# A change to a kernel

A Trainium2 kernel in raw Bass. Each change is traced through the code before it is run; then its result is given, and at the end why.

## The inputs

From the reference program:

~~~python
kernel_name = 'mk_flamingo_gated_d2_seqx_r8_d456e7'
~~~

The reference program's inputs, by name, type and shape:

~~~text
x: float32 [16, 64, 512]
ctx_4096: float32 [16, 64, 512]
g_xattn: float32 [2]
g_ffn: float32 [2]
L0_xattn_Wq: float32 [64, 64]
L0_xattn_bq: float32 [64]
L0_xattn_Wk: float32 [64, 64]
L0_xattn_bk: float32 [64]
L0_xattn_Wv: float32 [64, 64]
L0_xattn_bv: float32 [64]
L0_ffn_gate: float32 [8, 16]
L0_ffn_kernel: float32 [512, 512]
L0_ffn_bias: float32 [512]
L0_ffn_lora_A: float32 [16, 32, 512]
L0_ffn_lora_B: float32 [16, 512, 32]
L0_ffn_lora_A_shared: float32 [32, 512]
L0_ffn_lora_B_shared: float32 [512, 32]
L1_xattn_Wq: float32 [64, 64]
L1_xattn_bq: float32 [64]
L1_xattn_Wk: float32 [64, 64]
L1_xattn_bk: float32 [64]
L1_xattn_Wv: float32 [64, 64]
L1_xattn_bv: float32 [64]
L1_xattn_Wo: float32 [64, 64]
L1_xattn_bo: float32 [64]
L1_ffn_quantized_weights: int8 [512, 512]
L1_ffn_scale_values: float32 [4096, 1]
L1_ffn_bias: float32 [512]
~~~

## The kernel

This version passes the check below. Parts that the changes do not touch are left out, as marked.

~~~python
from contextlib import ExitStack
import concourse.bass as bass
from concourse import mybir
F32 = mybir.dt.float32
F32R = mybir.dt.float32r
I8 = mybir.dt.int8
I32 = mybir.dt.int32
ALU = mybir.AluOpType
ACT = mybir.ActivationFunctionType
AX = mybir.AxisListType
P = 128
C = 64
T = 512
NB = 16
PAIRS = NB * C // P
KC = T // P
H = 8
E = T // H
NL, R = 16, 32
QB_ = 64
EPS = 1e-5
Q1 = C + 1
def flamingo_two_layers(nc, a, out):
    with ExitStack() as ctx:
        def sb(name, shape, dt=F32):
            return ctx.enter_context(nc.sbuf_tensor(name, shape, dt))
        def ps(name, shape):
            return ctx.enter_context(nc.psum_tensor(name, shape, F32))
        def sem(name):
            return ctx.enter_context(nc.semaphore(name))
        scores = [ps("scores0", [P, 2, T]), ps("scores1", [P, 2, T])]
        bank_a = ps("bank_a", [P, T])
        bank_b = ps("bank_b", [P, T])
        gen = ps("gen", [P, 2, T])
        g6, g7 = gen[:, 0, :], gen[:, 1, :]
# ... lines 36 to 45 left out
        m_lo = sb("m_lo", [C, Q1], F32R)
        qk_bias = sb("qk_bias", [Q1, 1])
        diag = sb("diag", [P, 5, P])
        diag_t = sb("diag_t", [P, 5, P])
# ... lines 50 to 83 left out
        b1_row = sb("b1_row", [P, T])
        x_ln = sb("x_ln", [P, T])
        x_res = sb("x_res", [P, T])
        ctx2 = sb("ctx2", [P, 2, T])
        ca = sb("ca", [Q1, 2, T], F32R)
        cb = sb("cb", [P, 2, T], F32R)
        qa = sb("qa", [Q1, 2, T], F32R)
        qb = sb("qb", [P, 2, T], F32R)
        neg_max = sb("neg_max", [P, 2, KC])
        prob = sb("prob", [P, 2, KC, T])
        half = sb("half", [P, 2, T])
        prob_sum = sb("prob_sum", [P, 2, T])
        v0 = sb("v0", [P, KC, P])
        numer = sb("numer", [P, T])
        denom = sb("denom", [P, T])
        recip = sb("recip", [P, T])
        att = numer
# ... lines 101 to 135 left out
        pool_const = sem("pool_const")
# ... lines 137 to 174 left out
        ca_done = sem("ca_done")
        cb_hi_done = sem("cb_hi_done")
        cb_lo_done = sem("cb_lo_done")
        qk_ready = sem("qk_ready")
        qa_done = sem("qa_done")
        qb_hi_done = sem("qb_hi_done")
        qb_lo_done = sem("qb_lo_done")
        nat_ready = sem("nat_ready")
# ... lines 183 to 186 left out
        exp_done = sem("exp_done")
        v0_ready = sem("v0_ready")
        v0_done = sem("v0_done")
        num_ready = sem("num_ready")
        numer_done = sem("numer_done")
        half_done = sem("half_done")
        sum_done = sem("sum_done")
        den_ready = sem("den_ready")
        denom_done = sem("denom_done")
        recip_done = sem("recip_done")
        att_done = sem("att_done")
# ... lines 198 to 236 left out
        def rows_of(dram, p):
            return dram[bass.ds(p * P, P), :]
        def whole(ap):
            return ap.rearrange("p a b -> p (a b)")
        def tail_ffn1(p):
            return (scores[0][:, 0, :], scores[0][:, 1, :], scores[1][:, 0, :])[p - PAIRS + 3]
        block = ctx.enter_context(nc.Block())
        def passed(eng):
            eng.sem_inc(waits_passed, 1)
        def run(eng, before, step):
            before()
            step(0, True, False, False, False)
            step(1, True, True, False, False)
            step(2, True, True, True, False)
            with eng.Fori(3, PAIRS - 1) as t:
                step(t, True, True, True, True)
            step(PAIRS - 1, True, True, True, True, last=True)
            step(PAIRS, False, True, True, False)
            step(PAIRS + 1, False, False, True, False)
        @block.sync
        def _(sp):
            def load_ctx2(p):
                for k in range(2):
                    sp.dma_start(ctx2[C * k:C * k + C],
                                 rows_of(c_rows, p).rearrange("(b c) t -> c b t", b=2)).then_inc(ctx2_in, 16)
            def store(p):
                sp.wait_ge(x4_done, p + 1)
                sp.dma_start(rows_of(o_rows, p), x4[:]).then_inc(stored, 16)
            def before():
                sp.sem_inc(stored, 16)
                load_ctx2(0)
                sp.dma_start(x_ln[:], rows_of(x_rows, 0)).then_inc(x_ln_in, 16)
                sp.dma_start(gates[:, 0:2], a["g_xattn"].partition_broadcast(P)).then_inc(w_gates, 16)
                sp.dma_start(gates[:, 2:4], a["g_ffn"].partition_broadcast(P)).then_inc(w_gates, 16)
                for k in range(2):
                    half = slice(C * k, C * k + C)
                    sp.dma_start(diag[half, V0, half], a["L0_xattn_Wv"]).then_inc(w_v0, 16)
                    sp.dma_start(bv0_col[half, :], a["L0_xattn_bv"].unsqueeze(1)).then_inc(w_v0, 16)
                sp.dma_start(gate_t[:], a["L0_ffn_gate"].rearrange("b n -> n b"), allow_slow_non_contiguous=True).then_inc(w_lora_a, 16)
                sp.dma_start(lora_a[:], a["L0_ffn_lora_A"].rearrange("(c n) r i -> (n r) c i", n=4)).then_inc(w_lora_a, 16)
                sp.dma_start(share_a[:], a["L0_ffn_lora_A_shared"]).then_inc(w_lora_a, 16)
                for n, name in ((WK, "L1_xattn_Wk"), (WV, "L1_xattn_Wv"), (WQ, "L1_xattn_Wq"), (WO, "L1_xattn_Wo")):
                    for k in range(2):
                        half = slice(C * k, C * k + C)
                        sp.dma_start(diag[half, n, half], a[name]).then_inc(w_attn1, 16)
                for dst, name in ((bq1_row, "L1_xattn_bq"), (bk1_row, "L1_xattn_bk")):
                    sp.dma_start(dst[:], a[name].unsqueeze(0).unsqueeze(0).broadcast_to([P, 2, C])).then_inc(w_attn1, 16)
                for dst, name in ((bv1_col, "L1_xattn_bv"), (bo_col, "L1_xattn_bo")):
                    for k in range(2):
                        sp.dma_start(dst[C * k:C * k + C, :], a[name].unsqueeze(1)).then_inc(w_attn1, 16)
                sp.dma_start(x_res[:], rows_of(x_rows, 0)).then_inc(x_res_in, 16)
                sp.dma_start(q_words[:], a["L1_ffn_quantized_weights"].rearrange("(k p) i -> p k i", p=P)).then_inc(w_ffn1, 16)
                sp.dma_start(q_scale[:], a["L1_ffn_scale_values"].rearrange("(k p j) u -> p k (j u)", p=P, k=KC)).then_inc(w_ffn1, 16)
                sp.dma_start(b1_row[:], a["L1_ffn_bias"].partition_broadcast(P)).then_inc(w_ffn1, 16)
                sp.dma_start(share_b[:], a["L0_ffn_lora_B_shared"].rearrange("(k p) r -> p k r", p=P)).then_inc(w_lora_b, 16)
                sp.dma_start(lora_b[:], a["L0_ffn_lora_B"].rearrange("n (a o) r -> (n a) o r", a=PAIRS)).then_inc(w_lora_b, 16)
                sp.dma_start(low_b[C:Q1], a["L0_ffn_bias"].unsqueeze(0).unsqueeze(0).broadcast_to([1, PAIRS, T])).then_inc(w_lora_b, 16)
                sp.dma_start(kern[:], a["L0_ffn_kernel"].rearrange("(k p) o -> p k o", p=P)).then_inc(w_kern, 16)
            def step(t, A, B, Cc, D, last=False):
                if A:
                    if B:
                        sp.wait_ge(v1_ready, t)
                    sp.dma_start(ctx1[:], rows_of(c_rows, t)).then_inc(ctx1_in, 16)
                if A and not last:
                    sp.wait_ge(ln_done[0], t + 1)
                    sp.dma_start(x_ln[:], rows_of(x_rows, t + 1)).then_inc(x_ln_in, 16)
                if A and B:
                    sp.wait_ge(x1_done, t)
                    sp.dma_start(x_res[:], rows_of(x_rows, t)).then_inc(x_res_in, 16)
                if D:
                    store(t - 3)
                if B and not A:
                    store(PAIRS - 3)
                    store(PAIRS - 2)
                if Cc and not B:
                    store(PAIRS - 1)
                if A and not last:
                    sp.wait_ge(cb_lo_done, t + 1)
                    sp.wait_ge(ca_done, t + 1)
                    sp.wait_ge(cb_hi_done, t + 1)
                    load_ctx2(t + 1)
            run(sp, before, step)
            sp.wait_ge(stored, 16 * (PAIRS + 1))
        @block.scalar
        def _(act):
            def before():
                for k in range(2):
                    act.dma_start(wq_twice[:, k, :], a["L0_xattn_Wq"]).then_inc(w_m, 16)
                act.dma_start(wk_bk[:, 0:C], a["L0_xattn_Wk"]).then_inc(w_m, 16)
                act.dma_start(wk_bk[:, C:Q1], a["L0_xattn_bk"].unsqueeze(1)).then_inc(w_m, 16)
                act.dma_start(bq0[:], a["L0_xattn_bq"].unsqueeze(1)).then_inc(w_m, 16)
                split_ctx(0)
                act.wait_ge(w_gates, 16 * N_GATES)
                nc.scalar.activation(tg[:], gates[:], ACT.Tanh).then_inc(tg_done, 1)
            def effective_a(k):
                act.wait_ge(ae_ready, k + 1)
                nc.scalar.activation(ae_hi[:, :, k, :], gen[:, k % 2, 0:PAIRS * R].rearrange("p (b r) -> p b r", b=PAIRS),
                                     ACT.Copy).then_inc(ae_hi_done, 1)
            def shared_a():
                act.wait_ge(sh_ready, 1)
                nc.scalar.activation(low_a_hi[:, :, R:2 * R], g6[:, 0:P].rearrange("p (k r) -> p k r", k=KC),
                                     ACT.Copy).then_inc(ae_hi_done, 1)
            def turned_w1(k):
                act.wait_ge(w1_ready, k + 1)
                nc.scalar.activation(w1_hi[:, k, :], gen[:, k % 2, :], ACT.Copy).then_inc(w1_hi_done, 1)
            def effective_b(q):
                act.wait_ge(be_ready, 1)
                nc.scalar.activation(low_b[0:R].rearrange("r b (a m q) -> r (b a) m q", a=PAIRS, q=4)[:, :, :, q],
                                     gen[R * q:R * q + R].rearrange("r g (m x) -> r x (g m)", x=C),
                                     ACT.Copy).then_inc(be_done, 1)
            def split_ctx(p):
                act.wait_ge(ctx2_in, p * 32 + 32)
                if not (isinstance(p, int) and p == 0):
                    act.wait_ge(tr_ready, p * 4)
                nc.scalar.activation(cb[:], ctx2[:], ACT.Copy).then_inc(cb_hi_done, 1)
                nc.scalar.activation(ca[0:C], ctx2[0:C], ACT.Copy).then_inc(ca_done, 1)
            def exponentials(t, b, g):
                act.wait_ge(tr_ready, t * 4 + (2 * b + g + 1))
                nc.scalar.activation(prob[:, b, 2 * g:2 * g + 2, :], scores[g][:], ACT.Exp).then_inc(exp_done, 1)
            def step(t, A, B, Cc, D, last=False):
                first = isinstance(t, int) and t == 0
                if A:
                    for b in range(2):
                        act.wait_ge(qk_ready, t * 2 + (b + 1))
                        if isinstance(t, int) and t == 0:
                            act.wait_ge(m_done, 2)
                        nc.scalar.activation(qa[:, b, :], (bank_a, bank_b)[b][0:Q1, :], ACT.Identity,
                                             bias=qk_bias[:]).then_inc(qa_done, 1)
                if B:
                    act.wait_ge(xt_ready, t)
                    nc.scalar.activation(whole(xt_hi[:]), g6, ACT.Copy).then_inc(xt_hi_done, 1)
                if A:
                    for b in range(2):
                        act.wait_ge(qa_done, t * 2 + (b + 1))
                        nc.scalar.activation(qb[C:P, b, :], qa[0:C, b, :].bitcast(F32), ACT.Copy).then_inc(qb_hi_done, 1)
                if D:
                    act.wait_ge(f1_ready, t - 2)
                    nc.scalar.activation(ffn1_gated[:], g7, ACT.Copy, scale=tg[:, GF1:GF1 + 1]).then_inc(gated_done, 1)
                if B:
                    act.wait_ge(low_ready, t)
                    nc.scalar.activation(low[0:C, :], g7[0:C, 0:P], ACT.Copy).then_inc(low_done, 1)
                if first:
                    effective_a(0)
                if A:
                    exponentials(t, 0, 0)
                    act.wait_ge(v0_ready, t + 1)
                    nc.scalar.activation(whole(v0[:]), bank_a[:], ACT.Copy).then_inc(v0_done, 1)
                if first:
                    effective_a(1)
                if A:
                    exponentials(t, 0, 1)
                if Cc:
                    act.wait_ge(yt_ready, t - 1)
                    nc.scalar.activation(whole(yt_hi[:]), g7, ACT.Copy).then_inc(yt_hi_done, 1)
                if A:
                    exponentials(t, 1, 0)
                    exponentials(t, 1, 1)
                if first:
                    effective_a(2)
                    act.wait_ge(w_kern, 16)
                    nc.scalar.activation(kern_hi[:], kern[:], ACT.Copy).then_inc(kern_hi_done, 1)
                    effective_a(3)
                    shared_a()
                if A and not last:
                    split_ctx(t + 1)
                if B:
                    act.wait_ge(shift_done, t)
                    nc.scalar.activation(prob1[:], shifted[:], ACT.Exp, scale=float(E) ** -0.5).then_inc(p1_done, 1)
                if A:
                    act.wait_ge(num_ready, t + 1)
                    nc.scalar.activation(numer[:], bank_a[:], ACT.Copy).then_inc(numer_done, 1)
                    act.wait_ge(den_ready, t + 1)
                    nc.scalar.activation(denom[:], bank_b[:], ACT.Copy).then_inc(denom_done, 1)
                if B:
                    act.wait_ge(pt_ready, t)
                    pt = gen[0:E].rearrange("e g (h d) -> e (g h) d", d=P)
                    for b in range(2):
                        nc.scalar.activation(prob1t[C * b:C * b + C], pt[:, :, C * b:C * b + C],
                                             ACT.Copy).then_inc(pt_done, 1)
                    act.wait_ge(o1_ready, t)
                    nc.scalar.activation(heads[:], g6, ACT.Copy).then_inc(heads_done, 1)
                if A:
                    if first:
                        act.wait_ge(sh_done, 1)
                        nc.scalar.activation(low_b[R:2 * R, PAIRS // 2:],
                                             share_bt[R:2 * R, :].unsqueeze(1).broadcast_to([R, PAIRS // 2, T]),
                                             ACT.Copy).then_inc(low_b_done, 1)
                        effective_b(2)
                        effective_b(3)
# ... lines 426 to 433 left out
        def _(pe):
            mm = nc.tensor.matmul
            def before():
                pe.wait_ge(w_m, 16 * N_M)
                mm(bank_a[:, 0:Q1], whole(wq_twice[:]), wk_bk[:], start=True, stop=True).then_inc(m_ready, 1)
                mm(bank_b[0:Q1, 0:1], wk_bk[:], bq0[:], start=True, stop=True).then_inc(m_ready, 1)
            def gate_and_wv0():
                pe.wait_ge(w_lora_a, 16 * N_LORA_A)
# ... lines 442 to 449 left out
            def turn_diag():
                pe.wait_ge(w_attn1, 16 * N_ATTN1)
                for n in (WQ, WK, WV, WO):
                    last = nc.tensor.transpose(g7[:, (n - 1) * P:n * P], diag[:, n, :], ident[:])
                last.then_inc(diag_ready, 1)
            def effective_a(k):
                if k == 0:
                    pe.wait_ge(mix_done, 2)
                    pe.wait_ge(diag_done, 1)
                elif k == 1:
                    pe.wait_ge(diag_done, 5)
                else:
                    pe.wait_ge(ae_lo_done, k - 1)
                for c in range(KC):
                    last = mm(gen[:, k % 2, 0:PAIRS * R], lora_a[:, c, k * P:k * P + P],
                              mix_a[:, c * PAIRS:(c + 1) * PAIRS, :].rearrange("p b r -> p (b r)"),
                              start=(c == 0), stop=(c == KC - 1))
                last.then_inc(ae_ready, 1)
            def shared():
                pe.wait_ge(ae_lo_done, 3)
                for k in range(KC):
                    last = nc.tensor.transpose(g6[:, k * R:k * R + R], share_a[:, k * P:k * P + P], ident[0:R, 0:R])
                last.then_inc(sh_ready, 1)
                pe.wait_ge(w_lora_b, 16 * N_LORA_B)
                pe.wait_ge(ae_lo_done, 4)
                for k in range(KC):
                    last = nc.tensor.transpose(g7[0:R, k * P:k * P + P], share_b[:, k, :], ident[:])
                last.then_inc(sh_ready, 1)
            def turn_w1(k):
                pe.wait_ge(w1_deq_done, KC)
                if k < 2:
                    pe.wait_ge(be_done, 4)
                else:
                    pe.wait_ge(w1_lo_done, k - 1)
                for o in range(KC):
                    last = nc.tensor.transpose(gen[:, k % 2, o * P:o * P + P], w1_deq[:, o, k * P:k * P + P], ident[:])
                last.then_inc(w1_ready, 1)
            def effective_b():
                pe.wait_ge(ae_lo_done, 5)
                pe.wait_ge(sh_done, 1)
                for o in range(C):
                    q, m = o % 4, o // 4
                    last = mm(gen[R * q:R * q + R, m // 8, (m % 8) * C:(m % 8) * C + C], lora_b[:, o, :],
                              whole(mix_b[:]), start=True, stop=True)
                last.then_inc(be_ready, 1)
            def make_qk(t):
                pe.wait_ge(cb_lo_done, t + 1)
                pe.wait_ge(ca_done, t + 1)
                if isinstance(t, int) and t == 0:
                    pe.wait_ge(m_done, 3)
                else:
                    pe.wait_ge(numer_done, t)
                    pe.wait_ge(denom_done, t)
                for b in range(2):
                    to = (bank_a, bank_b)[b][0:Q1, :]
                    mm(to, m_hi[:], cb[:, b, :], start=True, stop=False)
                    mm(to, m_lo[:], ca[0:C, b, :], start=False, stop=True).then_inc(qk_ready, 1)
            def natural(t, b, g):
                pe.wait_ge(qa_done, t * 2 + (b + 1))
                if b == 0 and not (isinstance(t, int) and t == 0):
                    if g == 0:
                        pe.wait_ge(k1_done, t)
# ... lines 512 to 516 left out
                for j in range(2):
                    c = 2 * g + j
                    last = mm(scores[g][:, j, :], qa[:, b, c * P:c * P + P], ca[:, b, :], start=True, stop=True)
                last.then_inc(nat_ready, 1)
            def max_rows(t, b):
                pe.wait_ge(max_done, t * 4 + (2 * b + 2))
                if b == 0:
                    pe.wait_ge(qb_lo_done, t * 2 + 2)
                else:
                    pe.wait_ge(row_done, t * 2 + 1)
                for c in range(KC):
                    last = nc.tensor.transpose(bank_b[0:1, c * P:c * P + P], neg_max[:, b, c:c + 1], ident[:])
                last.then_inc(row_ready, 1)
            def transposed(t, b, g):
                pe.wait_ge(row_done, t * 2 + (b + 1))
                pe.wait_ge(qb_lo_done, t * 2 + (b + 1))
                pe.wait_ge(qb_hi_done, t * 2 + (b + 1))
                if b == 0:
                    pe.wait_ge(max_done, t * 4 + (g + 3))
                else:
                    pe.wait_ge(exp_done, t * 4 + (g + 1))
                for j in range(2):
                    c = 2 * g + j
                    mm(scores[g][:, j, :], ca[:, b, c * P:c * P + P], qa[:, b, :], start=True, stop=False)
                    last = mm(scores[g][:, j, :], cb[:, b, c * P:c * P + P], qb[:, b, :], start=False, stop=True)
                last.then_inc(tr_ready, 1)
            def make_v0(t):
                pe.wait_ge(ln_done[0], t + 1)
                pe.wait_ge(qb_lo_done, t * 2 + 1)
                for c in range(KC):
                    last = mm(bank_a[:, c * P:c * P + P], norm[0][:, c * P:c * P + P], diag_t[:, V0, :],
                              start=True, stop=True)
                last.then_inc(v0_ready, 1)
            def numerator(t, chunks):
                pe.wait_ge(v0_done, t + 1)
                for c in chunks:
                    if c % 2 == 0:
                        pe.wait_ge(exp_done, t * 4 + (3 + c // 2))
                    for b in range(2):
                        last = mm(bank_a[C * b:C * b + C, :], v0[:, c, C * b:C * b + C], prob[:, b, c, :],
                                  start=(c == 0), stop=(c == KC - 1))
                return last
            def denominator(t):
                pe.wait_ge(sum_done, t * 2 + 2)
                pe.wait_ge(row_done, t * 2 + 2)
                for b in range(2):
                    last = mm(bank_b[C * b:C * b + C, :], ones[:], prob_sum[:, b, :], start=True, stop=True)
                last.then_inc(den_ready, 1)
            def make_k1(t):
                pe.wait_ge(ctx1_in, t * 16 + 16)
                pe.wait_ge(exp_done, t * 4 + 3)
                for c in range(KC):
                    last = mm(scores[0][:, 0, c * P:c * P + P], ctx1[:, c * P:c * P + P], diag_t[:, WK, :], start=True, stop=True)
                last.then_inc(k1_ready, 1)
            def make_v1(t):
                mm(scores[0][:, 1, :], diag_t[:, WV, :], ctx1[:], start=True, stop=True).then_inc(v1_ready, 1)
# ... lines 573 to 601 left out
            def make_q1(t):
                pe.wait_ge(ln_done[2], t)
                for c in range(KC):
                    last = mm(g6[:, c * P:c * P + P], norm[2][:, c * P:c * P + P], diag_t[:, WQ, :], start=True, stop=True)
                last.then_inc(q1_ready, 1)
# ... lines 607 to 620 left out
            def turn_probs(t):
                pe.wait_ge(pn_done, t)
                passed(pe)
                for n in range(H):
                    last = nc.tensor.transpose(gen[0:E, n // 4, (n % 4) * P:(n % 4) * P + P], prob1[:, n, :], ident[:])
                last.then_inc(pt_ready, 1)
# ... lines 627 to 636 left out
            def project(t, bank):
                pe.wait_ge(heads_done, t - 1)
                mm(bank, diag_t[:, WO, :], heads[:], start=True, stop=True).then_inc(wo_ready, 1)
            def turn_y(t, A, B):
                pe.wait_ge(ln_done[3], t - 1)
                if B and not A:
                    pe.wait_ge(low_done, t)
                for c in range(KC):
                    last = nc.tensor.transpose(g7[:, c * P:c * P + P], norm[3][:, c * P:c * P + P], ident[:])
                last.then_inc(yt_ready, 1)
            def ffn1(p, bank, chunks):
                pe.wait_ge(yt_lo_done, p + 1)
                for c in chunks:
                    for n, (x, w) in enumerate(((yt_hi, w1_hi), (yt_hi, w1_lo), (yt_lo, w1_hi))):
                        last = mm(bank, x[:, c, :], w[:, c, :], start=(c == 0 and n == 0), stop=(c == KC - 1 and n == 2))
                return last
            def step(t, A, B, Cc, D, last=False):
# ... lines 654 to 656 left out
                if D:
                    ffn1(t - 3, g7, range(KC // 2))
                if B and not A:
                    pe.wait_ge(k1_done, PAIRS)
                    pe.wait_ge(v1_done, PAIRS)
                    ffn1(PAIRS - 3, tail_ffn1(PAIRS - 3), range(KC // 2))
                if B:
                    turn_x(t, Cc)
                if Cc and not A:
                    project(t, scores[1][:, 1, :])
                if A:
# ... lines 668 to 687 left out
                if B:
                    ffn0(t)
                if B and not A:
                    ffn1(PAIRS - 3, tail_ffn1(PAIRS - 3), range(KC // 2, KC)).then_inc(f1_ready, 1)
                if A:
# ... lines 693 to 697 left out
                if A:
                    transposed(t, 0, 1)
                if Cc and not B:
                    ffn1(PAIRS - 2, tail_ffn1(PAIRS - 2), [3]).then_inc(f1_ready, 1)
                if Cc:
# ... lines 703 to 706 left out
                    transposed(t, 1, 0)
                    transposed(t, 1, 1)
                if first:
                    effective_a(2)
                if B:
                    head_scores(t, Cc)
                if B and not A:
                    pe.wait_ge(v1_done, PAIRS)
                    ffn1(PAIRS - 2, tail_ffn1(PAIRS - 2), [0, 1])
                if A:
                    numerator(t, [0, 1])
                if first:
                    effective_a(3)
                if A:
                    numerator(t, [2, 3]).then_inc(num_ready, 1)
                if first:
                    shared()
                if A:
                    denominator(t)
                if first:
                    effective_b()
                if B:
                    turn_probs(t)
                if A:
                    make_k1(t)
                    make_v1(t)
                if B and not A:
                    ffn1(PAIRS - 2, tail_ffn1(PAIRS - 2), [2])
                if B:
                    head_values(t)
                if Cc and not B:
                    ffn1(PAIRS - 1, tail_ffn1(PAIRS - 1), range(KC)).then_inc(f1_ready, 1)
                if first:
                    for k in range(KC):
                        turn_w1(k)
            run(pe, before, step)
        @block.vector
        def _(dve):
            v = nc.vector
            def ln_stats(i, src, count):
                v.bn_stats(stats[i][:], src[:]).then_inc(bn_done[i], 1)
                dve.wait_ge(bn_done[i], count)
                passed(dve)
                v.bn_aggr(mean_var[i][:], stats[i][:]).then_inc(mv_done[i], 1)
            def ln_apply(i, src, count):
                dve.wait_ge(rstd_done[i], count)
                v.tensor_scalar(norm[i][:], src[:], mean_var[i][:, 0:1], rstd[i][:], ALU.subtract,
                                ALU.mult).then_inc(ln_done[i], 1)
            def split_ctx_low(p):
                dve.wait_ge(cb_hi_done, p + 1)
                v.tensor_tensor(cb[C:P], ctx2[C:P], cb[C:P].bitcast(F32), ALU.subtract).then_inc(cb_lo_done, 1)
            def before():
                v.memset(diag[0:C, :, C:P], 0.0)
                v.memset(diag[C:P, :, 0:C], 0.0)
                v.memset(ca[C:Q1].bitcast(F32), 1.0)
                v.memset(low[C:Q1, :], 1.0).then_inc(dve_const, 1)
                dve.wait_ge(pool_const, 2)
                v.tensor_reduce(eq_r[:], ident[:].rearrange("p (q r) -> p r q", q=4), AX.X, ALU.add).then_inc(gate_done, 1)
                v.tensor_reduce(eq_o[:], ident[:].rearrange("p (n o) -> p o n", n=NL), AX.X, ALU.add).then_inc(gate_done, 1)
                dve.wait_ge(m_ready, 1)
                v.tensor_copy(m_hi[:], bank_a[:, 0:Q1]).then_inc(m_hi_done, 1)
                dve.wait_ge(m_ready, 2)
                v.tensor_copy(qk_bias[:], bank_b[0:Q1, 0:1]).then_inc(m_done, 1)
                dve.wait_ge(m_hi_done, 1)
                v.tensor_tensor(m_lo[:], bank_a[0:C, 0:Q1], m_hi[0:C, :].bitcast(F32), ALU.subtract).then_inc(m_done, 2)
                split_ctx_low(0)
                dve.wait_ge(x_ln_in, 16)
                ln_stats(0, x_ln, 1)
                ln_apply(0, x_ln, 1)
            def gate_and_wv0():
                dve.wait_ge(tg_done, 1)
                dve.wait_ge(gate_ready, 1)
                v.tensor_scalar(diag_t[:, V0, :], g6[:, P:2 * P], tg[:, GX0:GX0 + 1], None, ALU.mult).then_inc(diag_done, 1)
                v.tensor_scalar(bv0_col[:], bv0_col[:], tg[:, GX0:GX0 + 1], None, ALU.mult).then_inc(row_bias_done, 1)
                v.tensor_copy(gate_p[:], g6[:, 0:5 * PAIRS]).then_inc(gate_done, 1)
                dve.wait_ge(gate_done, 3)
                v.tensor_tensor(mix_a[:], gate_p[:, 0:KC * PAIRS].unsqueeze(2).broadcast_to([P, KC * PAIRS, R]),
                                eq_r[:].unsqueeze(1).broadcast_to([P, KC * PAIRS, R]), ALU.mult).then_inc(mix_done, 1)
                v.tensor_tensor(mix_b[:], gate_p[:, KC * PAIRS:].unsqueeze(2).broadcast_to([P, PAIRS, PAIRS]),
                                eq_o[:].unsqueeze(1).broadcast_to([P, PAIRS, PAIRS]), ALU.mult).then_inc(mix_done, 1)
            def turned_diag():
                dve.wait_ge(diag_ready, 1)
                for n in (WQ, WK, WV):
                    v.tensor_copy(diag_t[:, n, :], g7[:, (n - 1) * P:n * P]).then_inc(diag_done, 1)
                v.tensor_scalar(diag_t[:, WO, :], g7[:, (WO - 1) * P:WO * P], tg[:, GX1:GX1 + 1], None,
                                ALU.mult).then_inc(diag_done, 1)
                v.tensor_scalar(bo_col[:], bo_col[:], tg[:, GX1:GX1 + 1], None, ALU.mult).then_inc(row_bias_done, 1)
            def effective_a(k):
                dve.wait_ge(ae_hi_done, k + 1)
                v.tensor_tensor(ae_lo[:, :, k, :], gen[:, k % 2, 0:PAIRS * R].rearrange("p (b r) -> p b r", b=PAIRS),
                                ae_hi[:, :, k, :].bitcast(F32), ALU.subtract).then_inc(ae_lo_done, 1)
            def shared():
                dve.wait_ge(ae_hi_done, KC + 1)
                v.tensor_tensor(low_a_lo[:, :, R:2 * R], g6[:, 0:P].rearrange("p (k r) -> p k r", k=KC),
                                low_a_hi[:, :, R:2 * R].bitcast(F32), ALU.subtract).then_inc(ae_lo_done, 1)
                dve.wait_ge(sh_ready, 2)
                v.tensor_copy(share_bt[R:2 * R, :], g7[0:R, :]).then_inc(sh_done, 1)
            def spread_shared_b():
                dve.wait_ge(sh_done, 1)
                v.tensor_copy(low_b[R:2 * R, 0:PAIRS // 2],
                              share_bt[R:2 * R, :].unsqueeze(1).broadcast_to([R, PAIRS // 2, T])).then_inc(low_b_done, 1)
            def dequantise_w1():
                dve.wait_ge(w_ffn1, 16 * N_FFN1)
                for k in range(KC):
                    v.tensor_tensor(w1_deq[:, k, :].rearrange("p (j i) -> p j i", i=QB_),
                                    q8[:, k, :].rearrange("p (j i) -> p j i", i=QB_),
                                    q_scale[:, k, :].unsqueeze(2).broadcast_to([P, T // QB_, QB_]), ALU.mult).then_inc(w1_deq_done, 1)
                v.tensor_scalar(b1_row[:], b1_row[:], tg[:, GF1:GF1 + 1], None, ALU.mult).then_inc(b1_done, 1)
            def turned_w1(k):
                dve.wait_ge(w1_hi_done, k + 1)
                v.tensor_tensor(w1_lo[:, k, :], gen[:, k % 2, :], w1_hi[:, k, :].bitcast(F32),
                                ALU.subtract).then_inc(w1_lo_done, 1)
            def effective_b(q):
                dve.wait_ge(be_ready, 1)
                v.tensor_copy(low_b[0:R].rearrange("r b (a m q) -> r (b a) m q", a=PAIRS, q=4)[:, :, :, q],
                              gen[R * q:R * q + R].rearrange("r g (m x) -> r x (g m)", x=C)).then_inc(be_done, 1)
            def output_projected(t, bank, again):
                dve.wait_ge(wo_ready, t - 1)
                if again:
                    dve.wait_ge(x3b_done, t - 2)
                v.scalar_tensor_tensor(out=x3[:], in0=bank, scalar=bo_col[:], in1=x2[:], op0=ALU.add,
                                       op1=ALU.add).then_inc(x3_done, 1)
            def finish(p):
                dve.wait_ge(x3b_done, p + 1)
                dve.wait_ge(stored, 16 * (p + 1))
                dve.wait_ge(f1_ready, p + 1)
                v.scalar_tensor_tensor(out=x4[:], in0=tail_ffn1(p), scalar=tg[:, GF1:GF1 + 1], in1=x3b[:],
                                       op0=ALU.mult, op1=ALU.add).then_inc(x4_done, 1)
            def maximum(t, b, g):
                dve.wait_ge(nat_ready, t * 4 + (2 * b + g + 1))
                v.tensor_reduce(neg_max[:, b, 2 * g:2 * g + 2], scores[g][:], AX.X, ALU.max,
                                negate=True).then_inc(max_done, 1)
            def shift_row(t, b):
                dve.wait_ge(row_ready, t * 2 + (b + 1))
                v.tensor_tensor(qa[C:Q1, b, :], bank_b[0:1, :], qa[C:Q1, b, :].bitcast(F32), ALU.add).then_inc(row_done, 1)
            def step(t, A, B, Cc, D, last=False):
                first = isinstance(t, int) and t == 0
                if A:
                    for b in range(2):
                        dve.wait_ge(qa_done, t * 2 + (b + 1))
                        v.scalar_tensor_tensor(out=qb[0:C, b, :], in0=(bank_a, bank_b)[b][0:C, :], scalar=qk_bias[0:C, :],
                                               in1=qa[0:C, b, :].bitcast(F32), op0=ALU.add, op1=ALU.subtract).then_inc(qb_lo_done, 1)
                if B:
                    dve.wait_ge(xt_hi_done, t)
                    v.tensor_tensor(whole(xt_lo[:]), g6, whole(xt_hi[:]).bitcast(F32), ALU.subtract).then_inc(xt_lo_done, 1)
                if A:
                    maximum(t, 0, 0)
                    maximum(t, 0, 1)
                if first:
                    gate_and_wv0()
                if A:
                    maximum(t, 1, 0)
                    shift_row(t, 0)
                if Cc:
                    output_projected(t, g7 if A else scores[1][:, 1, :], D or not A)
                if A:
                    maximum(t, 1, 1)
# ... lines 864 to 869 left out
                if B:
                    dve.wait_ge(f0_ready, t)
                    v.scalar_tensor_tensor(out=x2[:], in0=g6, scalar=tg[:, GF0:GF0 + 1], in1=x1[:], op0=ALU.mult,
                                           op1=ALU.add).then_inc(x2_done, 1)
                    dve.wait_ge(x2_done, t)
                    ln_stats(2, x2, t)
                if Cc and not B:
                    finish(PAIRS - 2)
                if Cc:
                    ln_apply(3, x3, t - 1)
                if A:
                    shift_row(t, 1)
                if first:
                    effective_a(1)
                if B:
                    ln_apply(2, x2, t)
                if B and not A:
                    finish(PAIRS - 3)
                if B:
                    dve.wait_ge(q1_ready, t)
                    v.tensor_tensor(q1t[:], g6.rearrange("p (k m) -> p k m", k=KC),
                                    whole(bq1_row[:]).unsqueeze(1).broadcast_to([P, KC, P]), ALU.add).then_inc(q1_done, 1)
                if Cc:
                    dve.wait_ge(yt_hi_done, t - 1)
                    v.tensor_tensor(whole(yt_lo[:]), g7, whole(yt_hi[:]).bitcast(F32), ALU.subtract).then_inc(yt_lo_done, 1)
                if A and not last:
                    dve.wait_ge(x_ln_in, t * 16 + 32)
                    ln_stats(0, x_ln, t + 2)
                if B:
                    dve.wait_ge(s1_ready, t)
                    s1 = gen[:, :, 0:H // 2 * E].rearrange("p g (h e) -> p g h e", e=E)
                    v.tensor_reduce(head_max[:].rearrange("p (g h) -> p g h", g=2), s1, AX.X, ALU.max).then_inc(hmax_done, 1)
                    dve.wait_ge(hmax_done, t)
                    v.tensor_tensor(shifted[:].rearrange("p (g h) e -> p g h e", g=2), s1,
                                    head_max[:].rearrange("p (g h) -> p g h", g=2).unsqueeze(3).broadcast_to([P, 2, H // 2, E]),
                                    ALU.subtract).then_inc(shift_done, 1)
                if A and not last:
                    dve.wait_ge(v0_ready, t + 1)
                    ln_apply(0, x_ln, t + 2)
                if first:
                    dequantise_w1()
                    effective_a(2)
                    effective_a(3)
                    shared()
                if A and not last:
                    split_ctx_low(t + 1)
                if B:
                    dve.wait_ge(p1_done, t)
                    v.tensor_reduce(head_sum[:], prob1[:], AX.X, ALU.add).then_inc(hsum_done, 1)
                    dve.wait_ge(hsum_done, t)
                    v.reciprocal(head_rec[:], head_sum[:]).then_inc(hrec_done, 1)
                    dve.wait_ge(hrec_done, t)
                    v.tensor_tensor(prob1[:], prob1[:], head_rec[:].unsqueeze(2).broadcast_to([P, H, E]),
                                    ALU.mult).then_inc(pn_done, 1)
                if Cc and not B:
                    finish(PAIRS - 1)
                if A:
                    if first:
                        spread_shared_b()
                        effective_b(0)
                        effective_b(1)
                    dve.wait_ge(denom_done, t + 1)
                    v.reciprocal(recip[:], denom[:]).then_inc(recip_done, 1)
                    dve.wait_ge(recip_done, t + 1)
                    dve.wait_ge(numer_done, t + 1)
                    v.tensor_tensor(att[:], numer[:], recip[:], ALU.mult).then_inc(att_done, 1)
                    dve.wait_ge(att_done, t + 1)
                    dve.wait_ge(x_res_in, t * 16 + 16)
                    if isinstance(t, int) and t == 0:
                        dve.wait_ge(row_bias_done, 1)
                    v.scalar_tensor_tensor(out=x1[:], in0=att[:], scalar=bv0_col[:], in1=x_res[:],
                                           op0=ALU.add, op1=ALU.add).then_inc(x1_done, 1)
                    dve.wait_ge(x1_done, t + 1)
                    ln_stats(1, x1, t + 1)
                    if first:
                        turned_w1(0)
                        turned_w1(1)
                    dve.wait_ge(k1_ready, t + 1)
                    v.tensor_tensor(k1t[:], scores[0][:, 0, :].rearrange("p (k m) -> p k m", k=KC),
                                    whole(bk1_row[:]).unsqueeze(1).broadcast_to([P, KC, P]), ALU.add).then_inc(k1_done, 1)
                    ln_apply(1, x1, t + 1)
                if first:
                    turned_w1(2)
                    turned_w1(3)
            run(dve, before, step)
        @block.gpsimd
        def _(pool):
            g = nc.gpsimd
            def ln_rstd(i, count):
                pool.wait_ge(mv_done[i], count)
                passed(pool)
                g.tensor_scalar(var_eps[i][:], mean_var[i][:, 1:2], EPS, 1.0, ALU.add, ALU.mult).then_inc(eps_done[i], 1)
                pool.wait_ge(eps_done[i], count)
                g.tensor_tensor(rstd[i][:], var_eps[i][:], neg_half[:], ALU.pow).then_inc(rstd_done[i], 1)
            def add_pair(t, b, k):
                if k == 0 and not (b == 0 and isinstance(t, int) and t == 0):
                    pool.wait_ge(sum_done, t * 2 + b)
                pool.wait_ge(exp_done, t * 4 + (2 * b + k + 1))
                g.tensor_tensor(half[:, k, :], prob[:, b, 2 * k, :], prob[:, b, 2 * k + 1, :], ALU.add).then_inc(half_done, 1)
            def add_pairs(t, b):
                pool.wait_ge(half_done, t * 4 + (2 * b + 2))
                g.tensor_tensor(prob_sum[:, b, :], half[:, 0, :], half[:, 1, :], ALU.add).then_inc(sum_done, 1)
            def before():
                g.memset(neg_half[:], -0.5)
                g.memset(ones[:], 1.0)
                g.memset(low_a_hi[:, :, 2 * R:].bitcast(F32), 0.0)
                g.memset(low_a_lo[:, :, 2 * R:].bitcast(F32), 0.0)
                g.memset(sel_a[:], 0.0).then_inc(pool_zero, 1)
                g.memset(sel_b[:], 0.0).then_inc(pool_zero, 1)
                g.memset(ident[:], 0.0).then_inc(pool_zero, 1)
                pool.wait_ge(pool_zero, 3)
                g.affine_select(out=ident[:], in_=ident[:], compare_op=ALU.not_equal, fill=1.0, base=0,
                                pattern=[[-1, P]], channel_multiplier=1).then_inc(pool_const, 1)
                g.affine_select(out=sel_a[:], in_=sel_a[:], compare_op=ALU.not_equal, fill=1.0, base=0,
                                pattern=[[-4, KC], [-1, 4], [0, R]], channel_multiplier=1)
                g.affine_select(out=sel_b[:], in_=sel_b[:], compare_op=ALU.not_equal, fill=1.0, base=0,
                                pattern=[[-1, NL], [0, PAIRS]], channel_multiplier=1).then_inc(pool_const, 1)
                ln_rstd(0, 1)
            def step(t, A, B, Cc, D, last=False):
                first = isinstance(t, int) and t == 0
                if B:
                    if isinstance(t, int) and t == 1:
                        pool.wait_ge(ae_lo_done, 5)
                        pool.wait_ge(ae_hi_done, 5)
                    else:
                        pool.wait_ge(low_ready, t - 1)
                    for full, part in ((ae_hi, low_a_hi), (ae_lo, low_a_lo)):
                        g.tensor_copy(part[:, :, 0:R],
                                      full[:].rearrange("p b k r -> p (b k r)")[:, bass.ds((t - 1) * KC * R, KC * R)]
                                      .rearrange("p (k r) -> p k r", k=KC).bitcast(F32)).then_inc(low_a_done, 1)
                if D:
                    pool.wait_ge(x3b_done, t - 2)
                    pool.wait_ge(gated_done, t - 2)
                    pool.wait_ge(stored, t * 16 - 32)
                    g.tensor_tensor(x4[:], ffn1_gated[:], x3b[:], ALU.add).then_inc(x4_done, 1)
                if Cc:
                    ln_rstd(3, t - 1)
                if B:
                    ln_rstd(2, t)
                if A:
                    add_pair(t, 0, 0)
                    add_pair(t, 0, 1)
                    add_pairs(t, 0)
                    add_pair(t, 1, 0)
                if A and not last:
                    ln_rstd(0, t + 2)
                if A:
                    add_pair(t, 1, 1)
                    add_pairs(t, 1)
                if Cc:
                    if isinstance(t, int) and t == 2:
                        pool.wait_ge(b1_done, 1)
                    if not A:
                        pool.wait_ge(x4_done, t - 2)
                    g.tensor_tensor(x3b[:], x3[:], b1_row[:], ALU.add).then_inc(x3b_done, 1)
                if first:
                    pool.wait_ge(kern_hi_done, 1)
                    g.tensor_tensor(kern_lo[:], kern[:], kern_hi[:].bitcast(F32), ALU.subtract).then_inc(kern_lo_done, 1)
                if A:
                    ln_rstd(1, t + 1)
            run(pool, before, step)
_INS = ["x", "ctx_4096", "g_xattn", "g_ffn", "L0_xattn_Wq", "L0_xattn_bq", "L0_xattn_Wk", "L0_xattn_bk",
        "L0_xattn_Wv", "L0_xattn_bv", "L0_ffn_gate", "L0_ffn_kernel", "L0_ffn_bias", "L0_ffn_lora_A",
        "L0_ffn_lora_B", "L0_ffn_lora_A_shared", "L0_ffn_lora_B_shared", "L1_xattn_Wq", "L1_xattn_bq",
        "L1_xattn_Wk", "L1_xattn_bk", "L1_xattn_Wv", "L1_xattn_bv", "L1_xattn_Wo", "L1_xattn_bo",
        "L1_ffn_quantized_weights", "L1_ffn_scale_values", "L1_ffn_bias"]
def kernel(**inputs):
    import numpy as _np
    import concourse.bacc as _bacc
    from concourse import mybir as _mybir
    from concourse.bass_utils import run_bass_kernel_spmd as _run
    nc = _bacc.Bacc("TRN2", target_bir_lowering=False, num_devices=1)
    arrays, args = {}, {}
    for name in _INS:
        arr = _np.ascontiguousarray(inputs[name])
# ... lines 1045 to 1047 left out
        args[name] = nc.dram_tensor(f"in_{name}", arr.shape, _mybir.dt.from_np(arr.dtype), kind="ExternalInput").ap()
    out = nc.dram_tensor("out_x", (NB, C, T), _mybir.dt.float32, kind="ExternalOutput").ap()
# ... lines 1050 to 1053 left out
~~~

## The check

Each version is built for the chip and then run in the instruction-level simulator with its race detector on. The run must end, and the outputs must be finite and agree with the reference within bounds. A version can fail by a data race, a semaphore race, a deadlock, NaN or inf, wrong values, a read of memory that it has not written, or a refusal by the build. The simulator fills memory that was never written with NaN and refuses most reads of bytes that still belong to an earlier tile.

## Change 1, to the kernel above

~~~diff
--- before.py
+++ after.py
@@ -325,7 +325,8 @@
                 act.dma_start(wk_bk[:, 0:C], a["L0_xattn_Wk"]).then_inc(w_m, 16)
                 act.dma_start(wk_bk[:, C:Q1], a["L0_xattn_bk"].unsqueeze(1)).then_inc(w_m, 16)
                 act.dma_start(bq0[:], a["L0_xattn_bq"].unsqueeze(1)).then_inc(w_m, 16)
-                split_ctx(0)
+                split_ctx_b(0)
+                split_ctx_a(0)
                 act.wait_ge(w_gates, 16 * N_GATES)
                 nc.scalar.activation(tg[:], gates[:], ACT.Tanh).then_inc(tg_done, 1)
             def effective_a(k):
@@ -344,11 +345,12 @@
                 nc.scalar.activation(low_b[0:R].rearrange("r b (a m q) -> r (b a) m q", a=PAIRS, q=4)[:, :, :, q],
                                      gen[R * q:R * q + R].rearrange("r g (m x) -> r x (g m)", x=C),
                                      ACT.Copy).then_inc(be_done, 1)
-            def split_ctx(p):
+            def split_ctx_b(p):
                 act.wait_ge(ctx2_in, p * 32 + 32)
                 if not (isinstance(p, int) and p == 0):
                     act.wait_ge(tr_ready, p * 4)
                 nc.scalar.activation(cb[:], ctx2[:], ACT.Copy).then_inc(cb_hi_done, 1)
+            def split_ctx_a(p):
                 nc.scalar.activation(ca[0:C], ctx2[0:C], ACT.Copy).then_inc(ca_done, 1)
             def exponentials(t, b, g):
                 act.wait_ge(tr_ready, t * 4 + (2 * b + g + 1))
@@ -398,15 +400,17 @@
                     effective_a(3)
                     shared_a()
                 if A and not last:
-                    split_ctx(t + 1)
+                    split_ctx_b(t + 1)
                 if B:
                     act.wait_ge(shift_done, t)
                     nc.scalar.activation(prob1[:], shifted[:], ACT.Exp, scale=float(E) ** -0.5).then_inc(p1_done, 1)
                 if A:
+                    act.wait_ge(den_ready, t + 1)
+                    nc.scalar.activation(denom[:], bank_b[:], ACT.Copy).then_inc(denom_done, 1)
+                    if not last:
+                        split_ctx_a(t + 1)
                     act.wait_ge(num_ready, t + 1)
                     nc.scalar.activation(numer[:], bank_a[:], ACT.Copy).then_inc(numer_done, 1)
-                    act.wait_ge(den_ready, t + 1)
-                    nc.scalar.activation(denom[:], bank_b[:], ACT.Copy).then_inc(denom_done, 1)
                 if B:
                     act.wait_ge(pt_ready, t)
                     pt = gen[0:E].rearrange("e g (h d) -> e (g h) d", d=P)
@@ -718,11 +722,10 @@
                 if first:
                     effective_a(3)
                 if A:
+                    denominator(t)
                     numerator(t, [2, 3]).then_inc(num_ready, 1)
                 if first:
                     shared()
-                if A:
-                    denominator(t)
                 if first:
                     effective_b()
                 if B:
@@ -752,9 +755,9 @@
                 dve.wait_ge(rstd_done[i], count)
                 v.tensor_scalar(norm[i][:], src[:], mean_var[i][:, 0:1], rstd[i][:], ALU.subtract,
                                 ALU.mult).then_inc(ln_done[i], 1)
-            def split_ctx_low(p):
-                dve.wait_ge(cb_hi_done, p + 1)
-                v.tensor_tensor(cb[C:P], ctx2[C:P], cb[C:P].bitcast(F32), ALU.subtract).then_inc(cb_lo_done, 1)
+            def add_pairs(t, b):
+                dve.wait_ge(half_done, t * 4 + (2 * b + 2))
+                v.tensor_tensor(prob_sum[:, b, :], half[:, 0, :], half[:, 1, :], ALU.add).then_inc(sum_done, 1)
             def before():
                 v.memset(diag[0:C, :, C:P], 0.0)
                 v.memset(diag[C:P, :, 0:C], 0.0)
@@ -769,7 +772,6 @@
                 v.tensor_copy(qk_bias[:], bank_b[0:Q1, 0:1]).then_inc(m_done, 1)
                 dve.wait_ge(m_hi_done, 1)
                 v.tensor_tensor(m_lo[:], bank_a[0:C, 0:Q1], m_hi[0:C, :].bitcast(F32), ALU.subtract).then_inc(m_done, 2)
-                split_ctx_low(0)
                 dve.wait_ge(x_ln_in, 16)
                 ln_stats(0, x_ln, 1)
                 ln_apply(0, x_ln, 1)
@@ -895,6 +897,8 @@
                 if A and not last:
                     dve.wait_ge(x_ln_in, t * 16 + 32)
                     ln_stats(0, x_ln, t + 2)
+                if A:
+                    add_pairs(t, 0)
                 if B:
                     dve.wait_ge(s1_ready, t)
                     s1 = gen[:, :, 0:H // 2 * E].rearrange("p g (h e) -> p g h e", e=E)
@@ -903,16 +907,13 @@
                     v.tensor_tensor(shifted[:].rearrange("p (g h) e -> p g h e", g=2), s1,
                                     head_max[:].rearrange("p (g h) -> p g h", g=2).unsqueeze(3).broadcast_to([P, 2, H // 2, E]),
                                     ALU.subtract).then_inc(shift_done, 1)
-                if A and not last:
-                    dve.wait_ge(v0_ready, t + 1)
-                    ln_apply(0, x_ln, t + 2)
+                if A:
+                    add_pairs(t, 1)
                 if first:
                     dequantise_w1()
                     effective_a(2)
                     effective_a(3)
                     shared()
-                if A and not last:
-                    split_ctx_low(t + 1)
                 if B:
                     dve.wait_ge(p1_done, t)
                     v.tensor_reduce(head_sum[:], prob1[:], AX.X, ALU.add).then_inc(hsum_done, 1)
@@ -948,6 +949,9 @@
                     v.tensor_tensor(k1t[:], scores[0][:, 0, :].rearrange("p (k m) -> p k m", k=KC),
                                     whole(bk1_row[:]).unsqueeze(1).broadcast_to([P, KC, P]), ALU.add).then_inc(k1_done, 1)
                     ln_apply(1, x1, t + 1)
+                if A and not last:
+                    dve.wait_ge(v0_ready, t + 1)
+                    ln_apply(0, x_ln, t + 2)
                 if first:
                     turned_w1(2)
                     turned_w1(3)
@@ -966,9 +970,9 @@
                     pool.wait_ge(sum_done, t * 2 + b)
                 pool.wait_ge(exp_done, t * 4 + (2 * b + k + 1))
                 g.tensor_tensor(half[:, k, :], prob[:, b, 2 * k, :], prob[:, b, 2 * k + 1, :], ALU.add).then_inc(half_done, 1)
-            def add_pairs(t, b):
-                pool.wait_ge(half_done, t * 4 + (2 * b + 2))
-                g.tensor_tensor(prob_sum[:, b, :], half[:, 0, :], half[:, 1, :], ALU.add).then_inc(sum_done, 1)
+            def split_ctx_low(p):
+                pool.wait_ge(cb_hi_done, p + 1)
+                g.tensor_tensor(cb[C:P], ctx2[C:P], cb[C:P].bitcast(F32), ALU.subtract).then_inc(cb_lo_done, 1)
             def before():
                 g.memset(neg_half[:], -0.5)
                 g.memset(ones[:], 1.0)
@@ -984,6 +988,7 @@
                                 pattern=[[-4, KC], [-1, 4], [0, R]], channel_multiplier=1)
                 g.affine_select(out=sel_b[:], in_=sel_b[:], compare_op=ALU.not_equal, fill=1.0, base=0,
                                 pattern=[[-1, NL], [0, PAIRS]], channel_multiplier=1).then_inc(pool_const, 1)
+                split_ctx_low(0)
                 ln_rstd(0, 1)
             def step(t, A, B, Cc, D, last=False):
                 first = isinstance(t, int) and t == 0
@@ -1009,13 +1014,10 @@
                 if A:
                     add_pair(t, 0, 0)
                     add_pair(t, 0, 1)
-                    add_pairs(t, 0)
                     add_pair(t, 1, 0)
+                    add_pair(t, 1, 1)
                 if A and not last:
-                    ln_rstd(0, t + 2)
-                if A:
-                    add_pair(t, 1, 1)
-                    add_pairs(t, 1)
+                    split_ctx_low(t + 1)
                 if Cc:
                     if isinstance(t, int) and t == 2:
                         pool.wait_ge(b1_done, 1)
@@ -1027,6 +1029,8 @@
                     g.tensor_tensor(kern_lo[:], kern[:], kern_hi[:].bitcast(F32), ALU.subtract).then_inc(kern_lo_done, 1)
                 if A:
                     ln_rstd(1, t + 1)
+                if A and not last:
+                    ln_rstd(0, t + 2)
             run(pool, before, step)
 _INS = ["x", "ctx_4096", "g_xattn", "g_ffn", "L0_xattn_Wq", "L0_xattn_bq", "L0_xattn_Wk", "L0_xattn_bk",
         "L0_xattn_Wv", "L0_xattn_bv", "L0_ffn_gate", "L0_ffn_kernel", "L0_ffn_bias", "L0_ffn_lora_A",
~~~

### Trace

1. Hunks in order.
- ACT `before`: `split_ctx(0)` becomes `split_ctx_b(0)`, `split_ctx_a(0)`; `cb`, `ca`, `ctx2`.
- `split_ctx` is cut in two; the `ca[0:C]` copy has no waits of its own; `ctx2_in`, `tr_ready`, `ca_done`.
- ACT step: only the `cb` copy stays early; the `denom` copy and the `ca` copy now precede the `numer` copy.
- PE step: `denominator(t)` moves between `numerator(t, [0, 1])` and `numerator(t, [2, 3])`; `bank_a`, `bank_b`, `sum_done`, `row_done`.
- DVE: `split_ctx_low` leaves, `add_pairs` arrives; `prob_sum`, `half`, `half_done`, `sum_done`.
- DVE `before`: `split_ctx_low(0)` removed.
- DVE step: `add_pairs(t, 0)` after `ln_stats(0, x_ln, t + 2)`.
- DVE step: `add_pairs(t, 1)` replaces `ln_apply(0, ...)`; `split_ctx_low(t + 1)` removed.
- DVE step: `ln_apply(0, x_ln, t + 2)` moves to the end; `norm[0]`, `ln_done[0]`, `v0_ready`.
- Pool: `add_pairs` leaves, `split_ctx_low` arrives; `cb` (F32R), `cb_hi_done`, `cb_lo_done`.
- Pool `before`: `split_ctx_low(0)` added.
- Pool step: four `add_pair` calls, then `split_ctx_low(t + 1)`.
- Pool step: `ln_rstd(0, t + 2)` moves last; `mv_done[0]`, `rstd_done[0]`.

2. Does `split_ctx_a` run unguarded? It follows `split_ctx_b(t + 1)` on the ACT queue, whose waits `ctx2_in >= 32(t+1)+32` and `tr_ready >= 4(t+1)` have passed. At t=0 these are 64 and 4. All four `transposed` groups, the last printed readers of `ca`, have then completed. SP still holds `load_ctx2(t + 1)` behind `ca_done >= t + 1`. `make_qk(t + 1)` waits `ca_done >= t + 2`, so the read is ordered as well.

3. Who guards `half`? Pool waits `sum_done >= 2t + b` before k=0. At t=0, b=1 that is 1, the completion of DVE `add_pairs(0, 0)`, and k=1 follows on the same queue. At t=3, b=0 it is 6, from `add_pairs(2, 1)`. DVE waits `half_done >= 4t+2b+2`: 2, 4, then 14 and 16 at t=3, and 30, 32 at t=7. Only Pool increments `half_done` and only DVE increments `sum_done`, so each count has one source.

4. Can `prob_sum` be overwritten while `denominator(t - 1)` reads it? `add_pairs(t, 0)` comes after DVE's `denom_done >= t` wait of the previous step. That wait follows `den_ready`, which sits on the last denominator matmul. The skill's page "TensorE: Matmul & The Clock Gate" states that matmuls finish in program order, so both reads are done.

5. Can `prob` be overwritten under Pool's reads? `exponentials(t + 1, 0, 0)` follows ACT's `den_ready >= t + 1` wait. That implies `sum_done >= 2t+2` and so `half_done >= 4t+4`. All four Pool reads precede it.

6. Is there a cycle at t=0? PE order is `transposed(0,1,*)`, `effective_a(2)`, `numerator [0,1]`, `effective_a(3)`, `denominator(0)`.
- `effective_a(2)` needs `ae_lo_done >= 1` and `effective_a(3)` needs `>= 2`. DVE `effective_a(1)` is printed before `add_pairs(0, 0)`; `effective_a(0)` on DVE is not printed, and step lines are left out.
- `denominator(0)` needs `sum_done >= 2`. DVE reaches both `add_pairs` before `dequantise_w1`, `effective_a(2)` and `shared()`, which are the calls that depend on later PE work.
- Pool's four `add_pair` need `exp_done` 1..4, and ACT issues those before its `effective_a(2)`.
- Pool `split_ctx_low(1)` needs `cb_hi_done >= 2`. ACT gives it after `shared_a`, which needs `sh_ready >= 1` from PE `shared()`, after `denominator(0)`. Pool has no earlier-needed work queued behind it except `kern_lo` and `ln_rstd(1, 1)`, used later.
- ACT `denom` needs `den_ready`, already given; DVE `effective_b` needs `be_ready`, which needs `ae_lo_done >= 5` and `sh_done`, both earlier on DVE.
The first trip runs through.

7. Middle trip, t=3. DVE `add_pairs(3, 0)` needs `exp_done >= 14`, hence `transposed(3,0,1)`, which needs `row_done`, `qb_lo_done` and `max_done`, all earlier on DVE. Pool first runs `ln_rstd(3, 2)` and `ln_rstd(2, 3)`, fed by earlier DVE stats. `s1_ready` comes from `head_scores`, issued before `denominator`. `add_pairs(3, 1)` needs Pool `add_pair(3,1,1)`, which needs `sum_done >= 7` and `exp_done >= 16`; ACT's only waits before that are `tr_ready` and `yt_ready`. ACT then waits `shift_done`, given before `add_pairs(3, 1)`. `turn_probs` needs `pn_done`, which needs `p1_done`, issued before ACT's `den_ready` wait. No loop forms in the printed lines.

8. The layer-norm chain. DVE `ln_apply(1, x1, t + 1)` needs Pool `ln_rstd(1, t + 1)`, which now precedes `ln_rstd(0, t + 2)`; DVE applies them in the same order. `norm[0]` is rewritten after `v0_ready >= t + 1`. `make_v0(t + 1)` waits `ln_done[0] >= t + 2`. SP step t+1 waits `ln_done[0] >= t + 2` before reloading `x_ln`. Before that it waits `v1_ready >= t + 1`, from PE step t. `load_ctx2(t + 1)` was issued at the end of SP step t, needing `x1_done >= t` and step t-1 splits only. `mean_var[0]` is rewritten by `ln_stats(0, t + 3)` after `ln_apply(0, t + 2)`, with an `x_ln_in` wait that implies `ln_done[0] >= t + 2`. At t=7 both moved calls are skipped, giving counts up to 8.

9. PSUM. `denominator` writes `bank_b` with `start=True` while the `bank_a` group is open. The skill's page "PSUM — Partial Sum Buffer" states that the first-matmul flag clears bits only in the bank of its own output, so the `bank_a` sums survive. ACT reads `bank_b` while PE writes `bank_a`: different banks. `shift_row(t, 1)` reads of `bank_b` are covered by `row_done >= 2t+2`. `make_qk(t + 1)` still waits both `numer_done` and `denom_done`.

10. Is the Pool operand legal? `g.tensor_tensor(cb[C:P], ...)` writes `cb`, declared `F32R`, with both inputs in SBUF on partitions 64..127. The printed Pool `g.tensor_tensor(kern_lo[:], kern[:], kern_hi[:].bitcast(F32), ...)` has the same form, though the declaration of `kern_lo` is left out. On a float32r output from GpSimd the Trainium skill does not say. No PSUM operand is involved. The in-place read follows `cb_hi_done >= p + 1`, and `make_qk` and `load_ctx2` wait `cb_lo_done`. `cb_hi_done` implies `ctx2_in`, so `ctx2` has landed.

11. `passed` calls on `waits_passed`: the number per engine and step is unchanged, since `ln_rstd` only moved. No waiter on it is printed.

12. The removed DVE blocks took `cb_hi_done` and `v0_ready` waits with them. Nothing later on DVE touches `cb`, `ctx2` or `norm[0]` before the relocated `v0_ready` wait. `x3b` on Pool now comes after `split_ctx_low`; its DVE waiter `x3b_done >= t - 2` belongs to the next step.

13. No fault certain from the printed lines was found. The riskiest new access is Pool rewriting `half` while DVE reads it, closed by `pool.wait_ge(sum_done, t * 2 + b)`. Residual risks are a build refusal of the F32R output on GpSimd and an ordering in unseen lines. The forecast is a pass.

Verdict before the run: it passes the check (chance of passing: 77 in 100).

### Result

The version failed with a data race.

~~~text
RaceCondition: Serialization hazard (Pool instruction with Q7 core 4 reading SBUF partitions 64-79 then Pool instruction with Q7 core 0 reading SBUF partitions 64-79): the earlier instruction is Pool instruction #13 and engine Pool is only synchronized with Pool instructions through #11 when the current instruction issues; two Q7 cores both reading, or both writing, the same 16 SBUF partitions at the same time can corrupt data and hang the Pool engine (seen on trn2 hardware). Make the Pool engine wait for the earlier instruction's completion before it issues the current one.
Earlier instruction:
I-2187 :  PL TensorScalarAffineSelect out=[dt.float32@ident_set:[[128, 128], [1, 128]]] in=[R[Pool_val_1065353216_2188], dt.float32@ident_set:[[128, 128], [1, 128]]] base=0 pattern=[[-1, 128]] channel_multiplier=1 compare_op=AluOpType.not_equal fill_value=nan  update:S[pool_const]++1
Current instruction:
I-2197 :  PL TensorTensor wait:S[cb_hi_done]>=1 out=[dt.float32r@cb_set+65536:[[1024, 64], [1, 1024]]] in=[dt.float32@ctx2_set+65536:[[1024, 64], [1, 1024]], dt.float32@cb_set+65536:[[1024, 64], [1, 1024]]] op=AluOpType.subtract  update:S[cb_lo_done]++1
~~~

## Trying a fix

The message pairs Pool #13, the `ident` `affine_select` on partitions 0-127, with the moved `cb[C:P]` subtract. In the first, core 4 reads partitions 64-79. The second starts at partition 64, so core 0 reads them. Pool is synchronized only through #11; `cb_hi_done >= 1` orders ACT's work, not #13. Moving `split_ctx_low(0)` to Pool set it off. The two later selects are unwaited too. The slip recurs after the call, where `ln_rstd(0, 1)` starts at 0, and around `split_ctx_low(t + 1)`, between `add_pair(t, 1, 1)` and `x3b`, `kern_lo` or `ln_rstd(1, t + 1)`. The repair tried here puts a Pool completion wait on both sides: `pool_const >= 2` or `half_done >= 4t+4` before, `cb_lo_done >= p+1` after. This keeps the split on Pool.

~~~diff
--- before.py
+++ after.py
@@ -974,4 +974,5 @@
                 pool.wait_ge(cb_hi_done, p + 1)
                 g.tensor_tensor(cb[C:P], ctx2[C:P], cb[C:P].bitcast(F32), ALU.subtract).then_inc(cb_lo_done, 1)
+                pool.wait_ge(cb_lo_done, p + 1)
             def before():
                 g.memset(neg_half[:], -0.5)
@@ -989,4 +990,5 @@
                 g.affine_select(out=sel_b[:], in_=sel_b[:], compare_op=ALU.not_equal, fill=1.0, base=0,
                                 pattern=[[-1, NL], [0, PAIRS]], channel_multiplier=1).then_inc(pool_const, 1)
+                pool.wait_ge(pool_const, 2)
                 split_ctx_low(0)
                 ln_rstd(0, 1)
@@ -1018,4 +1020,5 @@
                     add_pair(t, 1, 1)
                 if A and not last:
+                    pool.wait_ge(half_done, t * 4 + 4)
                     split_ctx_low(t + 1)
                 if Cc:
~~~

Every Pool instruction starting at partition 64 now has its predecessor finished before it and is itself finished before the next one. All three waits count increments of earlier Pool instructions, so they add no cross-engine cycle: four `add_pair` calls per trip give `4t+4`, and one split per trip gives `t+2`. The remaining risks are a fault in left-out lines that the first message hid, and whether the wait on `pool_const` covers the `sel_a` select, which has no increment of its own. Chance of passing: 86 in 100.

The patched version passed the check.

The run confirms that no race is reported once Pool waits on both sides of the split; the patched version was not run on a chip. It cures the fault and keeps the split on Pool, giving up the overlap of the Q7 cores across it. No run tested the loop wait or the wait after the split alone. That `ln_rstd(0, 1)` "starts at 0" rests on declarations that are left out.

## Why change 1 failed

The deciding rule comes from the message: two Q7 cores must not both read, or both write, the same 16 partitions at once, even in different tensors. Before the change the subtraction ran on DVE and the printed Pool operands were not slices that start higher up, which protected these lines. The Trainium skill's "GPSIMD Engine Reference" agrees that consecutive Pool instructions do not order the cores.

The trace in hindsight. Step 10 reached the instruction and closed wrongly. It noted "both inputs in SBUF on partitions 64..127", then said the `kern_lo` subtraction "has the same form". That instruction takes `kern[:]` whole, while `cb[C:P]` and `ctx2[C:P]` are the only printed Pool operands sliced to start at a higher partition. The step checked dtype, PSUM and data waits, and did not ask whether Pool's queue order covered its neighbours. Steps 6 and 12 name Pool instructions that follow the split, but ask only when their results are needed, not which cores touch which partitions.

Step 7's "ACT's only waits before that are `tr_ready` and `yt_ready`" is false: `qk_ready`, `xt_ready`, `qa_done`, `f1_ready`, `low_ready` and `v0_ready` also stand there. Step 6 omits `ln_rstd(0, 2)` from the Pool work queued behind the split. It also says that `dequantise_w1`, `effective_a(2)` and `shared()` depend on later PE work: `dequantise_w1` waits only on `w_ffn1`, and PE issues its `effective_a(2)` before `denominator(0)`, so of the three only `shared()` does. Step 8's account of what stands before `load_ctx2(t + 1)` leaves out `v1_ready`, `ln_done[0]` and, in the loop, `x4_done`. Step 13 put the residual ordering risk "in unseen lines", while both instructions of the fault are printed. Its other risk, a build refusal of the F32R output on GpSimd, did not arise: the patched version keeps that output and passed. None of the slips in steps 6 to 8 bears on the result, and the semaphore counts in steps 2 to 8 recount correctly.

To carry over. When an instruction moves onto GpSimd, compare its start partition with those of the Pool instructions around it. If the starts differ so that different Q7 cores both read, or both write, the same 16 partitions, look for a wait on the earlier instruction's completion between the two, on whichever side of the moved instruction such a neighbour stands, even where the tensors are unrelated.
